# A change to a kernel

A Trainium2 kernel in raw Bass. Each change is traced through the code before it is run; then its result is given, and at the end why.

## The inputs

From the reference program:

~~~python
kernel_name = 'mk_conv_seq_d2_conv_nchw256_r2_a0c261'
~~~

The reference program's inputs, by name, type and shape:

~~~text
x: float32 [8, 128, 64, 64]
L0_conv_sa_wq: float32 [128, 128]
L0_conv_sa_wk: float32 [128, 128]
L0_conv_sa_wv: float32 [128, 128]
L0_conv_sa_wf: float32 [128, 128]
L0_conv_sa_bf: float32 [128]
L0_conv_ca_wq: float32 [128, 128]
L0_conv_ca_wk: float32 [128, 128]
L0_conv_ca_wv: float32 [128, 128]
L0_conv_ca_wf: float32 [128, 128]
L0_conv_ca_bf: float32 [128]
L0_conv_ln_self_g: float32 [128]
L0_conv_ln_self_b: float32 [128]
L0_conv_ln_cross_g: float32 [128]
L0_conv_ln_cross_b: float32 [128]
L0_conv_ffn_w1: float32 [128, 512]
L0_conv_ffn_b1: float32 [512]
L0_conv_ffn_w2: float32 [512, 128]
L0_conv_ffn_b2: float32 [128]
L0_conv_ln_out_g: float32 [128]
L0_conv_ln_out_b: float32 [128]
L1_conv_weight: float32 [128, 128, 3, 3]
L1_conv_gamma: float32 [128]
L1_conv_beta: float32 [128]
~~~

## The kernel

This version passes the check below. Parts that the changes do not touch are left out, as marked.

~~~python
from contextlib import ExitStack
from collections import namedtuple
import concourse.bass as bass
from concourse import mybir
ALU = mybir.AluOpType
ACT = mybir.ActivationFunctionType
AX = mybir.AxisListType
F32 = mybir.dt.float32
F16 = mybir.dt.float16
BF16 = mybir.dt.bfloat16
IMAGES, C, H, W = 8, 128, 64, 64
WIN = 8
TOK = WIN * WIN
HEADS = 8
DH = C // HEADS
STRIPS = H // WIN
ALL = IMAGES * STRIPS
SW = WIN * W
PAIRS = SW // (2 * TOK)
DOWN = 4
LH = H // DOWN
LT = LH * LH
LPAIRS = LT // (2 * TOK)
STRIDE = WIN // DOWN
KP = LH - STRIDE + WIN
KR = KP * WIN
DF = 512
FB = DF // C
VC = 34
MAP = W + 2
TAPS = 9
EPS = 1e-5
QS = DH ** -0.5
CHUNK = 1024
CHUNKS = H * W // CHUNK
RING = 4
LAG = 16
LOW_AFTER = 20
Unit = namedtuple("Unit", "kind no seq at pairs b slot first")
SELF = dict(load=-10.3, q=-7.8, q_hi=-7.6, q_lo=-7.45, q_move=-7.0, k=-6.8, k_hi=-6.6, k_lo=-6.45, k_move=-6.0,
            v=-5.8, v_hi=-5.6, v_lo=-5.45, v_move=-5.0, turn=4.16, turned=4.24, resid=5.2, project=6.2,
            stats=6.5, rstd=6.55, apply=6.9, spread=7.56, spread_out=7.66, store=8.0, pool=8.6)
CROSS = dict(load=-10.3, q=-7.8, q_hi=-7.6, q_lo=-7.45, q_move=-7.0, k_take=-6.9, k_move=-6.0, v_fetch=-5.0,
# ... lines 44 to 47 left out
LOW = dict(make_low=-9.6, q=-8.8, q_hi=-8.65, q_lo=-8.5, q_move=-8.0, k=-7.6, k_hi=-7.4, k_lo=-7.25, k_move=-6.8,
# ... lines 49 to 52 left out
LAST_CONV = dict(conv=15.6, conv_take=15.9, conv_stats=16.2)
def units_in_order():
    row = []
# ... lines 56 to 59 left out
    at, main, first, lows = 0, 0, 0, []
    for kind, no in kinds:
        if lows and at >= lows[0][1]:
            image = lows.pop(0)[0]
            row.append(Unit("low", image, len(row), at, LPAIRS, 2, 0, first))
            at, first = at + LPAIRS, first + LPAIRS
        row.append(Unit(kind, no, len(row), at, PAIRS, main % 2, main % RING, first))
        if kind == "self" and no % STRIPS == STRIPS - 1:
            lows.append((no // STRIPS, at + LOW_AFTER))
        at, main, first = at + PAIRS, main + 1, first + PAIRS
    return row
def stages_in_order(units):
    row = []
    for u in units:
        offsets = {"self": SELF, "cross": CROSS, "low": LOW}[u.kind]
        strip = u.no % STRIPS
        for stage, after in offsets.items():
            if not stage.startswith("conv"):
                row.append((u.at + after, stage, u, None))
            elif strip:
                row.append((u.at + after, stage, u, u.no - 1))
        if u.kind == "cross" and strip == STRIPS - 1:
            for stage, after in LAST_CONV.items():
                row.append((u.at + after, stage, u, u.no))
        for k in range(u.pairs):
            row.append((u.at + k - 1.0, "scores", u, k))
            row.append((u.at + k - 0.98, "exp", u, k))
            row.append((u.at + k - 0.96, "prob_lo", u, k))
            row.append((u.at + k - 1.95, "rough", u, k))
            row.append((u.at + k + 0.5, "weigh", u, k))
    row.sort(key=lambda r: r[0])
    return [r[1:] for r in row]
def attention_conv(nc, x, wq, wk, wv, wf, bias_rows, columns, w1, w2, convw, consts, out):
    units = units_in_order()
    order = stages_in_order(units)
    def numbered(*stages):
        found = {}
        for stage, u, what in order:
            if stage in stages:
                found[stage, u.seq, what] = len(found) + 1
        return found
    proj_no = numbered("q", "k", "v", "kk0", "kk1", "vv0", "vv1")
    turn_no = numbered("turn", "spread", "out")
    hid_no = numbered("h0", "h1", "h2", "h3", "conv")
    y_no = numbered("project")
    qmove_no = numbered("q_move")
# ... lines 106 to 126 left out
        for name, of in (("turn", before_turn), ("spread", before_spread), ("resid", before_resid)):
# ... lines 128 to 140 left out
    for u in units:
        if u.kind != "low":
            in_slot[u.seq] = last.get(("x", u.slot))
            last["x", u.slot] = u
    def pair_no(u, k):
        return u.first + k + 1
    def last_pair(u):
        return u.first + u.pairs
    def walk(stages):
        for stage, u, what in order:
            if stage in stages:
                if what is None:
                    stages[stage](u)
                else:
                    stages[stage](u, what)
    with ExitStack() as ctx:
        def sb(name, shape, dt=F32):
            return ctx.enter_context(nc.sbuf_tensor(name, shape, dt))
        def bank(name):
            return ctx.enter_context(nc.psum_tensor(name, [128, 512], F32))
        def sem(name):
            return ctx.enter_context(nc.semaphore(name))
        self_out = nc.dram_tensor("self_out", (ALL, C, SW), F32, kind="Internal").ap()
        ffn_out = nc.dram_tensor("ffn_out", (IMAGES, C, H * W), F32, kind="Internal").ap()
        values_out = nc.dram_tensor("values_out", (IMAGES, 2, KR, 2 * 4 * PAIRS * VC), F16, kind="Internal").ap()
# ... lines 166 to 168 left out
        columns_sb = sb("columns_sb", [128, 8 + FB])
        gain, shift = columns_sb[:, 0:3], columns_sb[:, 3:6]
        b1_sb, bn_sb = columns_sb[:, 6:6 + FB], columns_sb[:, 6 + FB:8 + FB]
        consts_sb = sb("consts_sb", [128, 128 + 8])
        ident, half_neg, eps = consts_sb[:, 0:128], consts_sb[:, 128:132], consts_sb[:, 132:136]
        convs = sb("convs", [128, TAPS, C], BF16)
        identb = sb("identb", [128, 128], BF16)
        ones2 = sb("ones2", [128, 128], F16)
        brow = sb("brow", [128, 3, PAIRS, C], F16)
        brow_f = sb("brow_f", [1, 3 * C])
        brow_hi = sb("brow_hi", [1, 3 * C], F16)
        brow_lo = sb("brow_lo", [1, 3 * C], F16)
        xin = sb("xin", [128, RING, SW])
        xlow = sb("xlow", [128, LT])
        q_flat = sb("q_flat", [128, 2, 2, PAIRS * TOK], F16)
        k_flat = sb("k_flat", [128, 2, 2, TOK, PAIRS], F16)
        q_flat_low = sb("q_flat_low", [128, 2, 2, LPAIRS * TOK], F16)
        k_flat_low = sb("k_flat_low", [128, 2, 2, TOK, LPAIRS], F16)
        v_flat = sb("v_flat", [128, 2, 4 * PAIRS, VC], F16)
        v_flat_low = sb("v_flat_low", [128, 2, 4 * LPAIRS, VC], F16)
        qs = [sb(f"qs{b}", [128, HEADS, PAIRS, TOK], F16) for b in range(2)]
        qs += [sb("qs2", [128, HEADS, LPAIRS, TOK], F16)]
        ks = [sb(f"ks{b}", [128, HEADS, 2, TOK, PAIRS], F16) for b in range(2)]
        ks += [sb("ks2", [128, HEADS, 2, TOK, LPAIRS], F16)]
        vb = [sb(f"vb{b}", [128, 2, 2, 4 * PAIRS, VC], F16) for b in range(2)]
        vb += [sb("vb2", [128, 2, 2, 4 * LPAIRS, VC], F16)]
        negmax = sb("negmax", [128, 2, 8], BF16)
        prob = sb("prob", [128, 2, 512])
        prob_hi = sb("prob_hi", [128, 2, 512], F16)
        prob_lo = sb("prob_lo", [128, 2, 512], F16)
        rden = sb("rden", [128, 2, 4, 2])
        onorm = sb("onorm", [128, 2, PAIRS, C])
        oT = sb("oT", [128, SW])
        stats = sb("stats", [128, PAIRS, 6])
        mv = sb("mv", [128, PAIRS, 2])
        vareps = sb("vareps", [128, PAIRS])
        rstd = sb("rstd", [128, PAIRS])
        xn = sb("xn", [128, SW])
        stats2 = sb("stats2", [128, PAIRS, 6])
# ... lines 208 to 216 left out
        kvx = sb("kvx", [128, 2, PAIRS, LH * WIN])
        k_image = sb("k_image", [128, 2, 2, 2, PAIRS, KR], F16)
        v_image = sb("v_image", [128, 2, 2, 4 * PAIRS, VC], F16)
        xf = sb("xf", [128, 2, SW])
        hid = sb("hid", [128, 2, SW])
        x2 = sb("x2", [128, 2, SW])
        smap = sb("smap", [128, MAP, MAP], BF16)
        yconv = sb("yconv", [128, IMAGES * H * W], F16)
        ystats = sb("ystats", [128, ALL, 6])
        bnv = sb("bnv", [128, 8])
        def rows_of(t):
            return t.rearrange("p a t -> p (a t)")
        lastx = [rows_of(xin[:, 0:2, :]), rows_of(xin[:, 2:4, :]), rows_of(hid[:, :, :]), rows_of(prob[:, :, :])]
        lasty = [onorm[:, :, :, :].rearrange("p a b t -> p (a b t)"), rows_of(x2[:, :, :])]
        ps_proj, ps_hid, ps_max, ps_s, ps_o, ps_t, ps_y, ps_y2 = (
            bank(n) for n in ("ps_proj", "ps_hid", "ps_max", "ps_s", "ps_o", "ps_t", "ps_y", "ps_y2"))
        s_setup = sem("s_setup")
        s_bias = sem("s_bias")
# ... lines 235 to 241 left out
        s_q_moved = [sem(f"s_q_moved{b}") for b in range(3)]
        s_k_moved = [sem(f"s_k_moved{b}") for b in range(3)]
        s_v_moved = [sem(f"s_v_moved{b}") for b in range(3)]
        s_v_kept = sem("s_v_kept")
# ... lines 246 to 248 left out
        s_proj_hi = sem("s_proj_hi")
        s_proj_lo = sem("s_proj_lo")
        s_k_taken = sem("s_k_taken")
        s_k_image = sem("s_k_image")
# ... lines 253 to 289 left out
        def which(u):
            return 1 if u.kind == "cross" else 0
        def tokens_of(u):
            return xlow[:, :] if u.kind == "low" else xin[:, u.slot, :]
        def flat_q(u):
            return q_flat_low if u.kind == "low" else q_flat
        def flat_k(u):
            return k_flat_low if u.kind == "low" else k_flat
        def flat_v(u):
            return v_flat_low if u.kind == "low" else v_flat
        def image_of(u):
            return u.no if u.kind == "low" else u.no // STRIPS
# ... lines 302 to 309 left out
        setup_loads += [(rows_of(hid[:, :, :])[:, 0:TAPS * C - 1024], convw[:, 1024:TAPS * C])]
        setup_loads += [(wf_sb[64 * h2:64 * h2 + 64, :, :], wf[h2].rearrange("m r n -> r m n")) for h2 in range(2)]
        setup_loads += [(w1_sb[:, :], w1), (w2_sb[:, :, :], w2.rearrange("(b f) n -> f b n", b=FB))]
        @block.sync
        def _(sp):
# ... lines 315 to 317 left out
            def setup_bias():
                sp.wait_ge(s_prep_v, 3)
                for part, src in ((0, brow_hi), (1, brow_lo)):
                    for p in range(PAIRS):
                        sp.dma_start(brow[part:part + 1, :, p, :], src[:, :].rearrange("p (a c) -> p a c", a=3)
                                     ).then_inc(s_brow, 16)
            def load(u):
                if in_slot[u.seq] is not None:
                    sp.wait_ge(s_resid, resid_no["resid", in_slot[u.seq].seq, None])
                if u.kind == "self":
                    sp.dma_start(xin[:, u.slot, :], x[u.no, :, :]).then_inc(s_xin[u.slot], 16)
                else:
                    sp.wait_ge(s_stored[u.no % 2], 16 * (u.no // 2 + 1))
                    sp.dma_start(xin[:, u.slot, :], self_out[u.no, :, :]).then_inc(s_xin[u.slot], 16)
            def move_q(u):
                sp.wait_ge(s_proj_lo, proj_no["q", u.seq, None])
                if same_b[u.seq] is not None:
                    sp.wait_ge(s_s, last_pair(same_b[u.seq]))
                for a in range(2):
                    for w in range(2):
                        for b in range(2):
                            r = 64 * a + 32 * w + 16 * b
                            sp.dma_start(qs[u.b][r:r + 16, :, :, :].rearrange("d h p t -> d h (p t)"),
                                         flat_q(u)[:, w, b, :]).then_inc(s_q_moved[u.b], 16)
            def move_k(u):
                if u.kind == "cross":
                    sp.wait_ge(s_k_taken, u.no + 1)
                else:
                    sp.wait_ge(s_proj_lo, proj_no["k", u.seq, None])
                if same_b[u.seq] is not None:
                    sp.wait_ge(s_s, last_pair(same_b[u.seq]))
                for a in range(2):
                    for w in range(2):
                        for b in range(2):
                            r = 64 * a + 32 * w + 16 * b
                            sp.dma_start(ks[u.b][r:r + 16, :, w, :, :].rearrange("d h t p -> d h (t p)"),
                                         flat_k(u)[:, a, w, :, :].rearrange("c t p -> c (t p)")
                                         ).then_inc(s_k_moved[u.b], 16)
            def move_v(u):
                sp.wait_ge(s_proj_lo, proj_no["v", u.seq, None])
                if same_b[u.seq] is not None:
                    sp.wait_ge(s_pv, last_pair(same_b[u.seq]))
                for w in range(2):
                    r = slice(64 * w, 64 * w + 64)
                    sp.dma_start(vb[u.b][r, w, :, :, :].rearrange("k a j c -> k (a j c)"),
                                 flat_v(u)[r, :, :, :].rearrange("k a j c -> k (a j c)")
                                 ).then_inc(s_v_moved[u.b], 16)
            def keep_v(u):
                sp.wait_ge(s_proj_lo, proj_no["vv1", u.seq, None])
                for w in range(2):
                    src = v_image[:, w, :, :, :].rearrange("k a j c -> k (a j c)")
                    sp.dma_start(values_out[u.no, w, 0:128, :], src).then_inc(s_v_kept, 16)
                    sp.dma_start(values_out[u.no, w, 128:KR, :], src[0:KR - 128, :]).then_inc(s_v_kept, 16)
            def fetch_v(u):
                sp.wait_ge(s_v_kept, 64 * (image_of(u) + 1))
                if same_b[u.seq] is not None:
                    sp.wait_ge(s_pv, last_pair(same_b[u.seq]))
                top = STRIDE * (u.no % STRIPS) * WIN
                for w in range(2):
                    sp.dma_start(vb[u.b][64 * w:64 * w + 64, w, :, :, :].rearrange("k a j c -> k (a j c)"),
                                 values_out[image_of(u), w, top:top + TOK, :]).then_inc(s_v_moved[u.b], 16)
            def store(u):
                sp.wait_ge(s_t_taken, turn_no["spread", u.seq, None])
                sp.dma_start(self_out[u.no, :, :], xa[:, u.no % 2, :]).then_inc(s_stored[u.no % 2], 16)
            def store_out(u):
                sp.wait_ge(s_t_taken, turn_no["out", u.seq, None])
                top = (u.no % STRIPS) * SW
                sp.dma_start(ffn_out[image_of(u), :, top:top + SW], x2[:, u.no % 2, :]
                             ).then_inc(s_x2_stored[u.no % 2], 16)
# ... lines 387 to 389 left out
            def chunk(dram, image, q):
                return dram[image, :, q * CHUNK:(q + 1) * CHUNK]
# ... lines 392 to 404 left out
            def last_store(image, q):
                sp.wait_ge(s_sum, image * CHUNKS + q + 1)
                sp.dma_start(chunk(out, image, q), lastx[q]).then_inc(s_last_out[q], 16)
# ... lines 408 to 420 left out
        def _(pe):
            mm = nc.tensor.matmul
            def project(u, w, stage):
                n = u.pairs * TOK
                src = tokens_of(u).rearrange("c (p w t) -> c w p t", w=2, t=TOK)
                for win in range(2):
                    done = mm(ps_proj[:, win * n:(win + 1) * n], w, src[:, win, :, :], start=True, stop=True,
                              skip_group_check=True)
                done.then_inc(s_proj, 1)
            def proj_free(stage, u):
                if proj_no[stage, u.seq, None] > 1:
                    pe.wait_ge(s_proj_lo, proj_no[stage, u.seq, None] - 1)
            def project_q(u):
                if u.kind == "low":
                    pe.wait_ge(s_xlow, u.no + 1)
                else:
                    pe.wait_ge(s_xin[u.slot], 16 * sum(w.kind != "low" and w.slot == u.slot
                                                       for w in units[:u.seq + 1]))
                proj_free("q", u)
                project(u, wq_sb[:, which(u), :], "q")
            def project_k(u):
                proj_free("k", u)
                project(u, wk_sb[:, 0, :], "k")
            def project_v(u):
                proj_free("v", u)
                src = tokens_of(u)
                for p in range(u.pairs):
                    done = mm(ps_proj[:, C * p:C * p + C], src[:, C * p:C * p + C], wv_sb[:, 0, :],
                              start=True, stop=True, skip_group_check=True)
                done.then_inc(s_proj, 1)
            def image_keys(u, win):
                if win == 0:
                    pe.wait_ge(s_kvx, u.no + 1)
                proj_free(f"kk{win}", u)
                mm(ps_proj[:, :], wk_sb[:, 1, :], kvx[:, win, :, :].rearrange("c p t -> c (p t)"), start=True,
                   stop=True, skip_group_check=True).then_inc(s_proj, 1)
            def image_values(u, half):
                proj_free(f"vv{half}", u)
                for win in range(2):
                    for p in range(2):
                        at = C * (2 * win + p)
                        done = mm(ps_proj[:, at:at + C], kvx[:, win, 2 * half + p, :],
                                  wv_sb[:, 1, :], start=True, stop=True, skip_group_check=True)
                done.then_inc(s_proj, 1)
            def rough_scores(u, k):
                if k == 0:
                    pe.wait_ge(s_q_moved[u.b], 128 * moves[u.seq])
                    pe.wait_ge(s_k_moved[u.b], 128 * moves[u.seq])
                if pair_no(u, k) > 1:
                    pe.wait_ge(s_neg, pair_no(u, k) - 1)
                for h in range(HEADS):
                    j, h2 = h // 2, h % 2
                    done = mm(ps_max[64 * h2:64 * h2 + 64, 128 * j:128 * j + 128], qs[u.b][:, h, k, :],
                              ks[u.b][:, h, :, :, k].rearrange("p w t -> p (w t)"), start=True, stop=True,
                              skip_group_check=True)
                done.then_inc(s_max, 1)
            def scores(u, k):
                if pair_no(u, k) > 1:
                    pe.wait_ge(s_exp, pair_no(u, k) - 1)
                for h in range(HEADS):
                    mm(ps_s[:, TOK * h:TOK * h + TOK], ks[u.b][:, h, :, :, k].rearrange("p w t -> p (w t)"),
                       qs[u.b][:, h, k, :], start=(h == 0), stop=False, skip_group_check=True)
                pe.wait_ge(s_neg, pair_no(u, k))
                for j in range(4):
                    for win in range(2):
                        done = mm(ps_s[64 * win:64 * win + 64, 128 * j:128 * j + 128],
                                  negmax[:, pair_no(u, k) % 2, 2 * j + win:2 * j + win + 1].to_broadcast([128, TOK]),
                                  identb[:, :], start=False, stop=True, skip_group_check=True)
                done.then_inc(s_s, 1)
            def weigh(u, k):
                if k == 0:
                    pe.wait_ge(s_v_moved[u.b], 32 * moves[u.seq])
                pe.wait_ge(s_prob, pair_no(u, k))
                if pair_no(u, k) > 1:
                    pe.wait_ge(s_on, pair_no(u, k) - 1)
                for j in range(4):
                    for n, (pp, part) in enumerate(((prob_hi, 0), (prob_lo, 0), (prob_hi, 1))):
                        done = mm(ps_o[:, 2 * VC * j:2 * VC * j + 2 * VC].rearrange("p (w c) -> p w c", w=2),
                                  pp[:, pair_no(u, k) % 2, 128 * j:128 * j + 128], vb[u.b][:, :, part, 4 * k + j, :],
                                  start=(j == 0 and n == 0), stop=(n == 2), skip_group_check=True)
                done.then_inc(s_pv, 1)
            def turn_free(stage, u):
                if turn_no[stage, u.seq, None] > 1:
                    pe.wait_ge(s_t_taken, turn_no[stage, u.seq, None] - 1)
            def turn_heads(u):
                pe.wait_ge(s_on, last_pair(u))
                turn_free("turn", u)
                for p in range(u.pairs):
                    done = mm(ps_t[:, C * p:C * p + C], onorm[:, u.seq % 2, p, :], ident[:, :], is_transpose=True,
                              start=True, stop=True, skip_group_check=True)
                done.then_inc(s_t, 1)
            def residual(ps, pairs, src, bias):
                for p in range(pairs):
                    mm(ps[:, C * p:C * p + C], src[:, C * p:C * p + C], ident[:, :], is_transpose=True,
                       start=(p == 0), stop=False, skip_group_check=True)
                return mm(ps[:, 0:C * pairs], ones2[:, :], brow[:, bias, 0:pairs, :].rearrange("p a c -> p (a c)"),
                          start=False, stop=False, skip_group_check=True)
            def attention_residual(u):
                if before_resid[u.seq] is not None:
                    pe.wait_ge(s_xn, xn_done[before_resid[u.seq].seq])
                residual(ps_y, u.pairs, tokens_of(u), which(u)).then_inc(s_resid, 1)
            def project_out(u):
                pe.wait_ge(s_t_taken, turn_no["turn", u.seq, None])
                for p in range(u.pairs):
                    done = mm(ps_y[:, C * p:C * p + C], oT[:, C * p:C * p + C], wf_sb[:, which(u), :],
                              start=False, stop=True, skip_group_check=True)
                done.then_inc(s_y, 1)
            def spread(u):
                turn_free("spread", u)
                for p in range(u.pairs):
                    pe.wait_ge(s_xn, xn_done[u.seq] - u.pairs + p + 1)
                    done = mm(ps_t[:, C * p:C * p + C], xn[:, C * p:C * p + C], ident[:, :], is_transpose=True,
                              start=True, stop=True, skip_group_check=True)
                done.then_inc(s_t, 1)
            def hid_free(n):
                if n > 1:
                    pe.wait_ge(s_hid_taken, n - 1)
            def hidden(u, b):
                if b == 0:
                    pe.wait_ge(s_t_taken, turn_no["spread", u.seq, None])
                hid_free(hid_no[f"h{b}", u.seq, None])
                mm(ps_hid[:, :], w1_sb[:, C * b:C * b + C], xf[:, u.no % 2, :], start=True, stop=True,
                   skip_group_check=True).then_inc(s_hid, 1)
            def ffn_residual(u):
                if u.no:
                    pe.wait_ge(s_xn2, PAIRS * u.no)
                residual(ps_y2, PAIRS, xf[:, u.no % 2, :], 2)
            def ffn_out_part(u, b):
                pe.wait_ge(s_hid_taken, hid_no[f"h{b}", u.seq, None])
                for p in range(PAIRS):
                    done = mm(ps_y2[:, C * p:C * p + C], hid[:, b % 2, C * p:C * p + C], w2_sb[:, b, :],
                              start=False, stop=(b == FB - 1), skip_group_check=True)
                done.then_inc(s_f, 1)
            def turn_out(u):
                turn_free("out", u)
                for p in range(PAIRS):
                    pe.wait_ge(s_xn2, PAIRS * u.no + p + 1)
                    done = mm(ps_t[:, C * p:C * p + C], xn2[:, C * p:C * p + C], ident[:, :], is_transpose=True,
                              start=True, stop=True, skip_group_check=True)
                done.then_inc(s_t, 1)
            def conv(u, strip):
                pe.wait_ge(s_t_taken, out_turn[u.no])
                hid_free(conv_hid[strip])
                top = strip % STRIPS * WIN
                for t in range(TAPS):
                    dy, dx = t // 3, t % 3
                    done = mm(ps_hid[:, :].rearrange("p (r w) -> p r w", r=WIN), convs[:, t, :],
                              smap[:, top + dy:top + dy + WIN, dx:dx + W],
                              start=(t == 0), stop=(t == TAPS - 1), skip_group_check=True)
                done.then_inc(s_hid, 1)
            pe.wait_ge(s_setup, 16 * len(setup_loads))
# ... lines 572 to 575 left out
            walk({"q": project_q, "k": project_k, "v": project_v, "rough": rough_scores, "scores": scores,
                  "weigh": weigh, "turn": turn_heads, "resid": attention_residual, "project": project_out,
                  "spread": spread, "h0": lambda u: hidden(u, 0), "h1": lambda u: hidden(u, 1),
                  "h2": lambda u: hidden(u, 2), "h3": lambda u: hidden(u, 3), "resid2": ffn_residual,
                  "f0": lambda u: ffn_out_part(u, 0), "f1": lambda u: ffn_out_part(u, 1),
                  "f2": lambda u: ffn_out_part(u, 2), "f3": lambda u: ffn_out_part(u, 3), "out": turn_out,
                  "conv": conv, "kk0": lambda u: image_keys(u, 0), "kk1": lambda u: image_keys(u, 1),
                  "vv0": lambda u: image_values(u, 0), "vv1": lambda u: image_values(u, 1)})
        @block.scalar
        def _(act):
            activation = nc.scalar.activation
            def q_hi(u):
                act.wait_ge(s_proj, proj_no["q", u.seq, None])
                if before_q[u.seq] is not None:
                    act.wait_ge(s_q_moved[before_q[u.seq].b], 128 * moves[before_q[u.seq].seq])
                n = 2 * u.pairs * TOK
                activation(flat_q(u)[:, :, 0, :], ps_proj[:, 0:n].rearrange("c (w t) -> c w t", w=2), ACT.Identity,
                           scale=QS).then_inc(s_proj_hi, 1)
            def k_hi(u):
                act.wait_ge(s_proj, proj_no["k", u.seq, None])
                if before_k[u.seq] is not None:
                    act.wait_ge(s_k_moved[before_k[u.seq].b], 128 * moves[before_k[u.seq].seq])
                n = 2 * u.pairs * TOK
                activation(flat_k(u)[:, 0, :, :, :].rearrange("c w t p -> c w p t"),
                           ps_proj[:, 0:n].rearrange("c (w p t) -> c w p t", w=2, t=TOK), ACT.Identity
                           ).then_inc(s_proj_hi, 1)
            def v_hi(u):
                act.wait_ge(s_proj, proj_no["v", u.seq, None])
                if u.kind == "self" and before_v[u.seq] is not None:
                    act.wait_ge(s_v_moved[before_v[u.seq].b], 32 * moves[before_v[u.seq].seq])
                n = u.pairs * C
                activation(flat_v(u)[:, 0, :, 0:32], ps_proj[:, 0:n].rearrange("k (j d) -> k j d", d=32), ACT.Identity
                           ).then_inc(s_proj_hi, 1)
            def kk_hi(u, win):
                act.wait_ge(s_proj, proj_no[f"kk{win}", u.seq, None])
                if win == 0 and u.no >= 2:
                    act.wait_ge(s_k_taken, STRIPS * (u.no - 1))
                activation(k_image[:, u.no % 2, 0, win, :, 0:128], ps_proj[:, :].rearrange("c (p t) -> c p t", p=PAIRS),
                           ACT.Identity).then_inc(s_proj_hi, 1)
            def vv_hi(u, half):
                act.wait_ge(s_proj, proj_no[f"vv{half}", u.seq, None])
                if half == 0 and u.no:
                    act.wait_ge(s_v_kept, 64 * u.no)
                activation(v_image[:, :, 0, 8 * half:8 * half + 8, 0:32],
                           ps_proj[:, :].rearrange("k (w j d) -> k w j d", w=2, d=32), ACT.Identity
                           ).then_inc(s_proj_hi, 1)
            def exponentials(u, k):
                act.wait_ge(s_s, pair_no(u, k))
                activation(prob[:, pair_no(u, k) % 2, :], ps_s[:, :], ACT.Exp)
                activation(prob_hi[:, pair_no(u, k) % 2, :], ps_s[:, :], ACT.Exp).then_inc(s_exp, 1)
            def take_turned(u):
                act.wait_ge(s_t, turn_no["turn", u.seq, None])
                if y_no["project", u.seq, None] > 1:
                    act.wait_ge(s_y, y_no["project", u.seq, None] - 1)
                n = u.pairs * C
                src = ps_t[:, 0:n].rearrange("p (a h t) -> p a h t", h=2, t=TOK)
                to = oT[:, 0:n].rearrange("p (a w t) -> p a w t", w=2, t=TOK)
                for win in range(2):
                    for h2 in range(2):
                        done = activation(to[64 * h2:64 * h2 + 64, :, win, :], src[64 * win:64 * win + 64, :, h2, :],
                                          ACT.Identity)
                done.then_inc(s_t_taken, 1)
            def take_spread(u):
# ... lines 639 to 652 left out
                m = which(u)
                activation(to, ps_t[:, 0:u.pairs * C], ACT.Identity, bias=shift[:, m:m + 1],
                           scale=gain[:, m:m + 1]).then_inc(s_t_taken, 1)
            def take_hidden(u, b):
                act.wait_ge(s_hid, hid_no[f"h{b}", u.seq, None])
                if FB * u.no + b >= 2:
                    act.wait_ge(s_f, FB * u.no + b - 1)
                activation(hid[:, b % 2, :], ps_hid[:, :], ACT.Relu, bias=b1_sb[:, b:b + 1]).then_inc(s_hid_taken, 1)
            def take_out(u):
# ... lines 662 to 664 left out
                src = ps_t[:, :].rearrange("p (v r w) -> p v r w", v=WIN, r=WIN)
                activation(x2[:, u.no % 2, :].rearrange("p (r v w) -> p v r w", r=WIN, v=WIN), src, ACT.Identity,
                           bias=shift[:, 2:3], scale=gain[:, 2:3])
                strip = u.no % STRIPS
# ... lines 669 to 673 left out
            def take_conv(u, strip):
                act.wait_ge(s_hid, conv_hid[strip])
                activation(yconv[:, strip * SW:strip * SW + SW], ps_hid[:, :], ACT.Identity).then_inc(s_hid_taken, 1)
            for to, src in setup_loads[1::2]:
                act.dma_start(to, src).then_inc(s_setup, 16)
# ... lines 679 to 696 left out
            for n in range(IMAGES * CHUNKS):
                if n >= 2:
                    act.wait_ge(s_sum, n - 1)
                activation(lasty[n % 2], yconv[:, n * CHUNK:n * CHUNK + CHUNK], ACT.Identity,
                           bias=bnv[:, 6:7], scale=bnv[:, 4:5]).then_inc(s_affine, 1)
        @block.vector
        def _(dve):
            v = nc.vector
            def q_lo(u):
                dve.wait_ge(s_proj_hi, proj_no["q", u.seq, None])
                n = 2 * u.pairs * TOK
                v.scalar_tensor_tensor(out=flat_q(u)[:, :, 1, :], in0=ps_proj[:, 0:n].rearrange("c (w t) -> c w t", w=2),
                                       scalar=QS, in1=flat_q(u)[:, :, 0, :], op0=ALU.mult, op1=ALU.subtract
                                       ).then_inc(s_proj_lo, 1)
            def k_lo(u):
                dve.wait_ge(s_proj_hi, proj_no["k", u.seq, None])
                n = 2 * u.pairs * TOK
                v.tensor_tensor(flat_k(u)[:, 1, :, :, :].rearrange("c w t p -> c w p t"),
                                ps_proj[:, 0:n].rearrange("c (w p t) -> c w p t", w=2, t=TOK),
                                flat_k(u)[:, 0, :, :, :].rearrange("c w t p -> c w p t"), ALU.subtract
                                ).then_inc(s_proj_lo, 1)
            def v_lo(u):
                dve.wait_ge(s_proj_hi, proj_no["v", u.seq, None])
                n = u.pairs * C
                v.tensor_tensor(flat_v(u)[:, 1, :, 0:32], ps_proj[:, 0:n].rearrange("k (j d) -> k j d", d=32),
                                flat_v(u)[:, 0, :, 0:32], ALU.subtract).then_inc(s_proj_lo, 1)
            def kk_lo(u, win):
                dve.wait_ge(s_proj_hi, proj_no[f"kk{win}", u.seq, None])
                v.tensor_tensor(k_image[:, u.no % 2, 1, win, :, 0:128],
                                ps_proj[:, :].rearrange("c (p t) -> c p t", p=PAIRS),
                                k_image[:, u.no % 2, 0, win, :, 0:128], ALU.subtract).then_inc(s_proj_lo, 1)
            def vv_lo(u, half):
                dve.wait_ge(s_proj_hi, proj_no[f"vv{half}", u.seq, None])
                v.tensor_tensor(v_image[:, :, 1, 8 * half:8 * half + 8, 0:32],
                                ps_proj[:, :].rearrange("k (w j d) -> k w j d", w=2, d=32),
                                v_image[:, :, 0, 8 * half:8 * half + 8, 0:32], ALU.subtract).then_inc(s_proj_lo, 1)
            def maxima(u, k):
                dve.wait_ge(s_max, pair_no(u, k))
                v.tensor_reduce(negmax[:, pair_no(u, k) % 2, :], ps_max[:, :].rearrange("p (a t) -> p a t", t=TOK), AX.X,
                                ALU.max, negate=True).then_inc(s_neg, 1)
            def normalise(u, k):
                dve.wait_ge(s_pv, pair_no(u, k))
                blocks = ps_o[:, 0:8 * VC].rearrange("p (j w c) -> p j w c", j=4, w=2)
                r2 = rden[:, pair_no(u, k) % 2, :, :]
                v.reciprocal(r2, blocks[:, :, :, 32]).then_inc(s_rden, 1)
                dve.wait_ge(s_rden, pair_no(u, k))
                for h2 in range(2):
                    r = slice(64 * h2, 64 * h2 + 64)
                    done = v.tensor_tensor(
                        onorm[r, u.seq % 2, k, :].rearrange("p (w j d) -> p j w d", w=2, j=4),
                        blocks[r, :, :, DH * h2:DH * h2 + DH],
                        r2[r, :, :].unsqueeze(3).to_broadcast([64, 4, 2, DH]), ALU.mult)
                done.then_inc(s_on, 1)
            def stats_of(u):
                n = y_no["project", u.seq, None]
                dve.wait_ge(s_y, n)
                for p in range(u.pairs):
                    done = v.bn_stats(stats[:, p, :], ps_y[:, C * p:C * p + C])
                done.then_inc(s_stats, 1)
                dve.wait_ge(s_stats, n)
                for p in range(u.pairs):
                    done = v.bn_aggr(mv[:, p, :], stats[:, p, :])
                done.then_inc(s_mv, 1)
            def apply_to(u):
                if before_spread[u.seq] is not None:
                    dve.wait_ge(s_t, turn_no["spread", before_spread[u.seq].seq, None])
                dve.wait_ge(s_rstd, y_no["project", u.seq, None])
                for p in range(u.pairs):
                    v.tensor_scalar(xn[:, C * p:C * p + C], ps_y[:, C * p:C * p + C], mv[:, p, 0:1],
                                    rstd[:, p:p + 1], ALU.subtract, ALU.mult).then_inc(s_xn, 1)
            def stats2_of(u):
                dve.wait_ge(s_f, FB * u.no + FB)
                for p in range(PAIRS):
                    done = v.bn_stats(stats2[:, p, :], ps_y2[:, C * p:C * p + C])
                done.then_inc(s_stats2, 1)
                dve.wait_ge(s_stats2, u.no + 1)
                for p in range(PAIRS):
                    done = v.bn_aggr(mv2[:, p, :], stats2[:, p, :])
                done.then_inc(s_mv2, 1)
            def apply2_to(u):
                if u.no:
                    dve.wait_ge(s_t, out_turn[u.no - 1])
                dve.wait_ge(s_rstd2, u.no + 1)
                for p in range(PAIRS):
                    v.tensor_scalar(xn2[:, C * p:C * p + C], ps_y2[:, C * p:C * p + C], mv2[:, p, 0:1],
                                    rstd2[:, p:p + 1], ALU.subtract, ALU.mult).then_inc(s_xn2, 1)
            def pool(u):
                dve.wait_ge(s_t_taken, turn_no["spread", u.seq, None])
                if u.no:
                    dve.wait_ge(s_pooled, u.no)
                v.tensor_reduce(colsum[:, :], xa[:, u.no % 2, :].rearrange("p (a f) -> p a f", f=DOWN), AX.X,
                                ALU.add).then_inc(s_colsum, 1)
                dve.wait_ge(s_colsum, u.no + 1)
                if u.no % STRIPS == 0 and u.no:
                    dve.wait_ge(s_xlow, u.no // STRIPS)
                v.tensor_reduce(low_sum[:, u.no % STRIPS, :].rearrange("p (w c) -> p w c", c=2),
                                colsum[:, :].rearrange("p (w r c) -> p w c r", r=DOWN, c=2), AX.X,
                                ALU.add).then_inc(s_pooled, 1)
            def make_low(u):
                dve.wait_ge(s_pooled, u.no * STRIPS + STRIPS)
                if u.no:
                    dve.wait_ge(s_resid, resid_no["resid", units_by["low", u.no - 1].seq, None])
                q = LH // WIN
                for wi in range(q):
                    done = v.tensor_scalar(
                        xlow[:, :].rearrange("p (a b s t) -> p a b s t", a=q, b=q, s=4)[:, wi, :, :, :],
                        low_sum[:, 4 * wi:4 * wi + 4, :].rearrange("p s (b t) -> p b s t", b=q),
                        1.0 / (DOWN * DOWN), None, ALU.mult)
                done.then_inc(s_xlow, 1)
# ... lines 806 to 817 left out
                                src[:, q * wi + wj, :, :, r, :])
                done.then_inc(s_kv0, 1)
                dve.wait_ge(s_kv0, u.no + 1)
                v.tensor_copy(kvpad[:, 0:LH, LH:KP], kvpad[:, 0:LH, 0:KP - LH]).then_inc(s_kv, 1)
            def conv_stats(u, strip):
                dve.wait_ge(s_hid_taken, conv_hid[strip])
                v.bn_stats(ystats[:, strip, :], yconv[:, strip * SW:strip * SW + SW]).then_inc(s_ystats, 1)
            dve.wait_ge(s_bias, 16)
            v.tensor_copy(brow_hi[:, :], brow_f[:, :]).then_inc(s_prep_v, 1)
            dve.wait_ge(s_prep_v, 1)
            v.memset(brow[:, :, :, :], 0.0)
            v.memset(ones2[:, :], 0.0).then_inc(s_prep_v, 1)
            dve.wait_ge(s_prep_v, 2)
            v.memset(ones2[0:2, :], 1.0)
            v.tensor_tensor(brow_lo[:, :], brow_f[:, :], brow_hi[:, :], ALU.subtract).then_inc(s_prep_v, 1)
            for b in range(3):
                v.memset(ks[b][:, :, :, :, :], 0.0)
            dve.wait_ge(s_setup, 16 * len(setup_loads))
            v.tensor_copy(identb[:, :], ident[:, :]).then_inc(s_prep_v, 1)
            dve.wait_ge(s_prep_v, 4)
            dve.wait_ge(s_prep_g, 2)
            walk({"q_lo": q_lo, "k_lo": k_lo, "v_lo": v_lo, "rough": maxima, "weigh": normalise, "stats": stats_of,
                  "apply": apply_to, "stats2": stats2_of, "apply2": apply2_to, "pool": pool, "make_low": make_low,
                  "pad": pad_low, "conv_stats": conv_stats, "kk0_lo": lambda u: kk_lo(u, 0),
                  "kk1_lo": lambda u: kk_lo(u, 1), "vv0_lo": lambda u: vv_lo(u, 0),
                  "vv1_lo": lambda u: vv_lo(u, 1)})
            dve.wait_ge(s_ystats, ALL)
            v.bn_aggr(bnv[:, 0:2], ystats[:, :, :].rearrange("p a b -> p (a b)")).then_inc(s_bn, 1)
            dve.wait_ge(s_bnr, 2)
            v.tensor_tensor(bnv[:, 4:5], bnv[:, 3:4], bn_sb[:, 0:1], ALU.mult).then_inc(s_bnab, 1)
            dve.wait_ge(s_bnab, 1)
            v.tensor_tensor(bnv[:, 5:6], bnv[:, 0:1], bnv[:, 4:5], ALU.mult).then_inc(s_bnab, 1)
            dve.wait_ge(s_bnab, 2)
            v.tensor_tensor(bnv[:, 6:7], bn_sb[:, 1:2], bnv[:, 5:6], ALU.subtract).then_inc(s_bnab, 1)
            for n in range(IMAGES * CHUNKS):
                q = n % CHUNKS
# ... lines 854 to 857 left out
        def _(pool):
            g = nc.gpsimd
            def inv_sqrt(var, var_eps, to, pairs, count, mv_done, var_done, rstd_done):
                pool.wait_ge(mv_done, count)
                g.tensor_tensor(var_eps[:, 0:pairs], var[:, 0:pairs, 1], eps[:, 0:pairs], ALU.add
                                ).then_inc(var_done, 1)
                pool.wait_ge(var_done, count)
                g.tensor_tensor(to[:, 0:pairs], var_eps[:, 0:pairs], half_neg[:, 0:pairs], ALU.pow
                                ).then_inc(rstd_done, 1)
            def split_prob(u, k):
                pool.wait_ge(s_exp, pair_no(u, k))
                i = pair_no(u, k) % 2
                g.tensor_tensor(prob_lo[:, i, :], prob[:, i, :], prob_hi[:, i, :], ALU.subtract).then_inc(s_prob, 1)
            def rstd_of(u):
                inv_sqrt(mv, vareps, rstd, u.pairs, y_no["project", u.seq, None], s_mv, s_var, s_rstd)
            def rstd2_of(u):
                inv_sqrt(mv2, vareps2, rstd2, PAIRS, u.no + 1, s_mv2, s_var2, s_rstd2)
            def expand(u):
                pool.wait_ge(s_kv, u.no + 1)
                if u.no:
                    pool.wait_ge(s_proj, proj_no["vv1", units_by["low", u.no - 1].seq, None])
                for win in range(2):
                    for p in range(PAIRS):
                        left = STRIDE * (2 * p + win)
                        done = g.tensor_copy(kvx[:, win, p, :].rearrange("c (r t) -> c r t", r=LH),
                                             kvpad[:, :, left:left + WIN])
                done.then_inc(s_kvx, 1)
            def wrap_keys(u):
                pool.wait_ge(s_proj_lo, proj_no["kk1", u.seq, None])
                k = k_image[:, u.no % 2, :, :, :, :].rearrange("c a w p t -> c (a w p) t")
                g.tensor_copy(k[:, :, 128:KR], k[:, :, 0:KR - 128]).then_inc(s_k_image, 1)
            def take_keys(u):
                pool.wait_ge(s_k_image, image_of(u) + 1)
                if before_k[u.seq] is not None:
                    pool.wait_ge(s_k_moved[before_k[u.seq].b], 128 * moves[before_k[u.seq].seq])
                top = STRIDE * (u.no % STRIPS) * WIN
                k = k_image[:, image_of(u) % 2, :, :, :, top:top + TOK]
                g.tensor_copy(k_flat[:, :, :, :, :].rearrange("c a w t p -> c (a w) p t"),
                              k.rearrange("c a w p t -> c (a w) p t")).then_inc(s_k_taken, 1)
            g.memset(smap[:, :, :], 0.0)
            for t in (v_image, vb[0], vb[1], vb[2]):
                g.memset(t[:, :, :, :, :], 0.0)
            for t in (v_flat, v_flat_low):
                last_set = g.memset(t[:, :, :, :], 0.0)
            last_set.then_inc(s_prep_g, 1)
            pool.wait_ge(s_prep_g, 1)
            g.memset(v_image[:, :, 0, :, 32:33], 1.0)
            g.memset(v_flat[:, 0, :, 32:33], 1.0)
            g.memset(v_flat_low[:, 0, :, 32:33], 1.0).then_inc(s_prep_g, 1)
            pool.wait_ge(s_setup, 16 * len(setup_loads))
            walk({"prob_lo": split_prob, "rstd": rstd_of, "rstd2": rstd2_of, "expand": expand, "k_wrap": wrap_keys,
                  "k_take": take_keys})
            pool.wait_ge(s_bn, 1)
# ... lines 911 to 913 left out
def kernel(**inputs):
# ... lines 915 to 919 left out
    both = lambda name: np.stack([L0["sa_" + name], L0["ca_" + name]])
    by_dim = lambda w: w.reshape(2, C, HEADS, DH).transpose(0, 1, 3, 2).reshape(2, C, C)
    consts = np.zeros((128, 136), np.float32)
    consts[:, 0:128] = np.eye(128)
    consts[:, 128:132] = -0.5
    consts[:, 132:136] = EPS
    arrays = {
        "x": a["x"].reshape(IMAGES, C, STRIPS, WIN, W // WIN, WIN).transpose(0, 2, 1, 4, 3, 5
                                                                             ).reshape(IMAGES * STRIPS, C, SW),
        "wq": by_dim(both("wq")), "wk": by_dim(both("wk")), "wv": both("wv"),
        "wf": both("wf").reshape(2, HEADS // 2, 2, DH, C).transpose(2, 0, 1, 3, 4).reshape(2, 2, C // 2, C),
        "bias_rows": np.stack([L0["sa_bf"], L0["ca_bf"], L0["ffn_b2"]]).reshape(1, 3 * C),
        "columns": np.concatenate([
# ... lines 933 to 939 left out
    }
    nc = bacc.Bacc("TRN2", target_bir_lowering=False, num_devices=1)
    maps, args = {}, {}
    for name, t in arrays.items():
        t = np.ascontiguousarray(t)
        maps["in_" + name] = t
        args[name] = nc.dram_tensor("in_" + name, t.shape, F32, kind="ExternalInput").ap()
    out = nc.dram_tensor("out_0", (IMAGES, C, H * W), F32, kind="ExternalOutput").ap()
# ... lines 948 to 951 left out
~~~

## The check

Each version is built for the chip and then run in the instruction-level simulator with its race detector on. The run must end, and the outputs must be finite and agree with the reference within bounds. A version can fail by a data race, a semaphore race, a deadlock, NaN or inf, wrong values, a read of memory that it has not written, or a refusal by the build. The simulator fills memory that was never written with NaN and refuses most reads of bytes that still belong to an earlier tile.

## Change 1, to the kernel above

~~~diff
--- before.py
+++ after.py
@@ -181,15 +181,15 @@
         xin = sb("xin", [128, RING, SW])
         xlow = sb("xlow", [128, LT])
         q_flat = sb("q_flat", [128, 2, 2, PAIRS * TOK], F16)
-        k_flat = sb("k_flat", [128, 2, 2, TOK, PAIRS], F16)
+        k_flat = sb("k_flat", [128, 2, 2, PAIRS * TOK], F16)
         q_flat_low = sb("q_flat_low", [128, 2, 2, LPAIRS * TOK], F16)
-        k_flat_low = sb("k_flat_low", [128, 2, 2, TOK, LPAIRS], F16)
+        k_flat_low = sb("k_flat_low", [128, 2, 2, LPAIRS * TOK], F16)
         v_flat = sb("v_flat", [128, 2, 4 * PAIRS, VC], F16)
         v_flat_low = sb("v_flat_low", [128, 2, 4 * LPAIRS, VC], F16)
         qs = [sb(f"qs{b}", [128, HEADS, PAIRS, TOK], F16) for b in range(2)]
         qs += [sb("qs2", [128, HEADS, LPAIRS, TOK], F16)]
-        ks = [sb(f"ks{b}", [128, HEADS, 2, TOK, PAIRS], F16) for b in range(2)]
-        ks += [sb("ks2", [128, HEADS, 2, TOK, LPAIRS], F16)]
+        ks = [sb(f"ks{b}", [128, HEADS, PAIRS, TOK], F16) for b in range(2)]
+        ks += [sb("ks2", [128, HEADS, LPAIRS, TOK], F16)]
         vb = [sb(f"vb{b}", [128, 2, 2, 4 * PAIRS, VC], F16) for b in range(2)]
         vb += [sb("vb2", [128, 2, 2, 4 * LPAIRS, VC], F16)]
         negmax = sb("negmax", [128, 2, 8], BF16)
@@ -336,7 +336,7 @@
                 for a in range(2):
                     for w in range(2):
                         for b in range(2):
-                            r = 64 * a + 32 * w + 16 * b
+                            r = 64 * w + 32 * a + 16 * b
                             sp.dma_start(qs[u.b][r:r + 16, :, :, :].rearrange("d h p t -> d h (p t)"),
                                          flat_q(u)[:, w, b, :]).then_inc(s_q_moved[u.b], 16)
             def move_k(u):
@@ -349,10 +349,9 @@
                 for a in range(2):
                     for w in range(2):
                         for b in range(2):
-                            r = 64 * a + 32 * w + 16 * b
-                            sp.dma_start(ks[u.b][r:r + 16, :, w, :, :].rearrange("d h t p -> d h (t p)"),
-                                         flat_k(u)[:, a, w, :, :].rearrange("c t p -> c (t p)")
-                                         ).then_inc(s_k_moved[u.b], 16)
+                            r = 64 * w + 32 * a + 16 * b
+                            sp.dma_start(ks[u.b][r:r + 16, :, :, :].rearrange("d h p t -> d h (p t)"),
+                                         flat_k(u)[:, a, w, :]).then_inc(s_k_moved[u.b], 16)
             def move_v(u):
                 sp.wait_ge(s_proj_lo, proj_no["v", u.seq, None])
                 if same_b[u.seq] is not None:
@@ -470,16 +469,19 @@
                     pe.wait_ge(s_neg, pair_no(u, k) - 1)
                 for h in range(HEADS):
                     j, h2 = h // 2, h % 2
-                    done = mm(ps_max[64 * h2:64 * h2 + 64, 128 * j:128 * j + 128], qs[u.b][:, h, k, :],
-                              ks[u.b][:, h, :, :, k].rearrange("p w t -> p (w t)"), start=True, stop=True,
-                              skip_group_check=True)
+                    for win in range(2):
+                        r, at = slice(64 * win, 64 * win + 64), 128 * j + 64 * win
+                        done = mm(ps_max[64 * h2:64 * h2 + 64, at:at + 64], qs[u.b][r, h, k, :],
+                                  ks[u.b][r, h, k, :], start=True, stop=True, skip_group_check=True)
                 done.then_inc(s_max, 1)
             def scores(u, k):
                 if pair_no(u, k) > 1:
                     pe.wait_ge(s_exp, pair_no(u, k) - 1)
                 for h in range(HEADS):
-                    mm(ps_s[:, TOK * h:TOK * h + TOK], ks[u.b][:, h, :, :, k].rearrange("p w t -> p (w t)"),
-                       qs[u.b][:, h, k, :], start=(h == 0), stop=False, skip_group_check=True)
+                    for win in range(2):
+                        r = slice(64 * win, 64 * win + 64)
+                        mm(ps_s[r, TOK * h:TOK * h + TOK], ks[u.b][r, h, k, :], qs[u.b][r, h, k, :],
+                           start=(h == 0), stop=False, skip_group_check=True)
                 pe.wait_ge(s_neg, pair_no(u, k))
                 for j in range(4):
                     for win in range(2):
@@ -596,8 +598,7 @@
                 if before_k[u.seq] is not None:
                     act.wait_ge(s_k_moved[before_k[u.seq].b], 128 * moves[before_k[u.seq].seq])
                 n = 2 * u.pairs * TOK
-                activation(flat_k(u)[:, 0, :, :, :].rearrange("c w t p -> c w p t"),
-                           ps_proj[:, 0:n].rearrange("c (w p t) -> c w p t", w=2, t=TOK), ACT.Identity
+                activation(flat_k(u)[:, 0, :, :], ps_proj[:, 0:n].rearrange("c (w t) -> c w t", w=2), ACT.Identity
                            ).then_inc(s_proj_hi, 1)
             def v_hi(u):
                 act.wait_ge(s_proj, proj_no["v", u.seq, None])
@@ -711,10 +712,8 @@
             def k_lo(u):
                 dve.wait_ge(s_proj_hi, proj_no["k", u.seq, None])
                 n = 2 * u.pairs * TOK
-                v.tensor_tensor(flat_k(u)[:, 1, :, :, :].rearrange("c w t p -> c w p t"),
-                                ps_proj[:, 0:n].rearrange("c (w p t) -> c w p t", w=2, t=TOK),
-                                flat_k(u)[:, 0, :, :, :].rearrange("c w t p -> c w p t"), ALU.subtract
-                                ).then_inc(s_proj_lo, 1)
+                v.tensor_tensor(flat_k(u)[:, 1, :, :], ps_proj[:, 0:n].rearrange("c (w t) -> c w t", w=2),
+                                flat_k(u)[:, 0, :, :], ALU.subtract).then_inc(s_proj_lo, 1)
             def v_lo(u):
                 dve.wait_ge(s_proj_hi, proj_no["v", u.seq, None])
                 n = u.pairs * C
@@ -830,8 +829,6 @@
             dve.wait_ge(s_prep_v, 2)
             v.memset(ones2[0:2, :], 1.0)
             v.tensor_tensor(brow_lo[:, :], brow_f[:, :], brow_hi[:, :], ALU.subtract).then_inc(s_prep_v, 1)
-            for b in range(3):
-                v.memset(ks[b][:, :, :, :, :], 0.0)
             dve.wait_ge(s_setup, 16 * len(setup_loads))
             v.tensor_copy(identb[:, :], ident[:, :]).then_inc(s_prep_v, 1)
             dve.wait_ge(s_prep_v, 4)
@@ -892,7 +889,7 @@
                     pool.wait_ge(s_k_moved[before_k[u.seq].b], 128 * moves[before_k[u.seq].seq])
                 top = STRIDE * (u.no % STRIPS) * WIN
                 k = k_image[:, image_of(u) % 2, :, :, :, top:top + TOK]
-                g.tensor_copy(k_flat[:, :, :, :, :].rearrange("c a w t p -> c (a w) p t"),
+                g.tensor_copy(k_flat[:, :, :, :].rearrange("c a w (p t) -> c (a w) p t", t=TOK),
                               k.rearrange("c a w p t -> c (a w) p t")).then_inc(s_k_taken, 1)
             g.memset(smap[:, :, :], 0.0)
             for t in (v_image, vb[0], vb[1], vb[2]):
~~~

### Trace

1. The diff, hunk by hunk.
 - Declarations: `k_flat`, `k_flat_low` lose the (TOK, PAIRS) split and become [128, 2, 2, pairs*TOK]; `ks` loses its window axis and becomes [128, HEADS, pairs, TOK].
 - `move_q`: destination row becomes `r = 64 * w + 32 * a + 16 * b`; `qs`, `s_q_moved`.
 - `move_k`: same row formula, plain (p t) copy; `ks`, `s_k_moved`.
 - `rough_scores`: one K=128, N=128 matmul per head becomes two K=64, N=64 matmuls per head; bank `ps_max`, `s_max`.
 - `scores`: one K=128, M=128 matmul per head becomes two K=64, M=64 ones; bank `ps_s`.
 - `k_hi`, `k_lo`: flat (w t) views; `ps_proj`, `s_proj_hi`, `s_proj_lo`.
 - VectorE setup: the zeroing of `ks[b]` is removed.
 - `take_keys`: destination view of `k_flat` is split as (p t).

2. Declarations. Here PAIRS = 512/128 = 4, LPAIRS = 256/128 = 2. A `ks` buffer goes from 8*2*64*4*2 = 8192 bytes per partition to 8*4*64*2 = 4096. `k_flat` keeps 2*2*256 elements. Space only shrinks.

3. Does the new row layout still compute the same products? For w=0 the rows are a=0: 0 and 16, a=1: 32 and 48; for w=1 they are 64, 80, 96, 112. `qs` gets `flat_q(u)[:, w, b, :]`, `ks` gets `flat_k(u)[:, a, w, :]`. Rows 0 to 63 hold q part b against k part a for the four (a, b) combinations of window 0, and rows 64 to 127 the same for window 1. Summing 64 rows gives (q_hi+q_lo)(k_hi+k_lo) for one window. The eight blocks of 16 tile all 128 rows. `by_dim` lays channels out as d*8+h, so the 128-partition source and the [16, 8, n] destination walk the same order, with n = 256 or 128. Values agree.

4. Do the counts still match? Both moves issue 2*2*2 = 8 copies of 16, which is 128, and PE waits `128 * moves[u.seq]`. `move_k` still waits on `s_proj_lo` or `s_k_taken`, and on `s_s` of the previous user of the slot. The last PE read of `ks` in `scores` precedes the `.then_inc(s_s, 1)` matmul, and the Trainium skill on TensorE says matmuls start and complete in program order. This reuse is closed.

5. Is the removed memset needed? Previously a window's `ks` rows were filled for one w only, and the other w half was zero from the memset. Now `ks[u.b][r:r + 16, :, :, :]` covers every head, pair and token, so the eight copies write every byte before `pe.wait_ge(s_k_moved...)` passes. The memset carried no increment; the `s_prep_v` thresholds 1, 2, 3 and 4 keep their four increments. Nothing is left unwritten.

6. `k_hi`: n = 2*4*64 = 512 for self and 256 for low; "c (w t) -> c w t" gives [128, 2, 256] or [128, 2, 128], equal to the `flat_k` part. `project` writes window win at `win * n` in (p t) order, so p and t agree with the new flat order. `k_lo` has the same shapes, one PSUM input and one fp16 SBUF input. `take_keys` splits 256 into p=4, t=64 and merges (a w), whose strides 512 and 256 merge evenly; its source is unchanged. These are fine.

7. `scores`, by hand. h=0, win=0: stationary rows 0-63, output `ps_s[0:64, 0:64]`, start; win=1: rows 64-127, output `ps_s[64:128, 0:64]`, start. Does the second start clear the first's bits? The zero region is the bank times the written quadrants: 0 and 1 for the first, 2 and 3 for the second. So each start is first in its own quadrants. For h=7 the columns are 448 to 511, start false, bits clear, overwrite. The `negmax` matmuls then add in columns already written. Accumulation is right. The two windows are, however, different row tiles writing one bank; here the quadrants differ. AWS's wording in the Trainium skill's PSUM page forbids the same bank, while its measured collision names bank times quadrant, so this place alone is uncertain.

8. `rough_scores`, by hand. h=0: j=0, h2=0. win=0: `r` = 0:64, so row tile 0, output `ps_max[0:64, 0:64]`. win=1: `r` = 64:128, so row tile 64, output `ps_max[0:64, 64:128]`. h=1: h2=1, outputs `ps_max[64:128, 0:64]` and `ps_max[64:128, 64:128]`. h=7: j=3, outputs at columns 384 and 448 of partitions 64 to 127. All values are disjoint and complete: 4*2*64 = 512 columns on both halves, each start overwriting its own region, nothing accumulating.

9. Are the win=0 and win=1 matmuls of one head ordered against each other in time? They stand next to each other on the PE queue with no wait between; only the last one of the pair increments `s_max`. They occupy disjoint row groups (rows 0-63 and 64-127 of the array) and the same column group, and both write quadrants 0 and 1 (for h2=0) of bank `ps_max`. The Trainium skill's TensorE page says matmuls on distinct row groups run concurrently, starting about 4 ns apart. Start and completion order does not keep their writes apart.

10. Does anything excuse this overlap? The PSUM page states that different row tiles may not access one bank at the same time, that software must order them, and that two TensorE writes from different row tiles of one tiling mode into one bank and quadrant raise `PSUM_COLLISION`, measured at 4 or more fp32 columns per matmul. These write 64 columns. Disjoint columns do not help, since a bank in a partition is one RAM. `pe.wait_ge(s_neg, ...)` orders the pair against VectorE's reading of the previous pair, not its two matmuls against each other. No line closes the question.

11. Did the kernel before the change meet this? Its printed matmuls use all 128 rows: `qs[u.b][:, h, k, :]`, `identb[:, :]`, and even the two-row bias goes through `ones2[:, :]` with zeros on the other 126 rows. With all row groups in use no two matmuls run as separate row tiles. The old zero half of `ks` served that purpose; the change introduces the first row tiles.

12. Weighing. Layout, counts, first writes, capacity and accumulation close. The fault left open is the unordered pair in `rough_scores`, met at the first pair of the first unit, with `scores` as a weaker second instance in different quadrants. The forecast is a PSUM bank conflict between unordered TensorE writes, reported as a data race; the remaining doubt is whether the detector models concurrent row tiles, since the arithmetic itself comes out right.

Verdict before the run: it fails with a data race (chance of passing: 30 in 100).

### Result

The version failed with a data race.

~~~text
PsumBankConflict: PSUM bank conflict (core 0): PE WRITE(ps_max) and the earlier PE WRITE(ps_max) both use PSUM bank 2, partitions 0-31, and nothing orders them: the earlier instruction is PE instruction #13 and engine PE is only synchronized with PE instructions through #10. PSUM collision: two Tensor Engine matmuls from different row tiles (stationary operands at SBUF partitions 0 and 64, tiling mode 64x64) write the same PSUM bank quadrant (partitions 0-63 and 0-63) without ordering. The PE array runs different row tiles of one tiling mode concurrently; on trn2 this is NRT error 1004 (PSUM_COLLISION) at 4 or more fp32 columns per matmul and silently wrong sums at 1-2 columns.
Prior Instruction I-4098 :  PE Matmult wait:S[s_k_moved0]>=128 out=[dt.float32@ps_max_set:[[512, 64], [1, 64]]] in=[dt.float16@ks0_set:[[2048, 64], [1, 64]], dt.float16@qs0_set:[[2048, 64], [1, 64]]] start_tensor_calc=True stop_tensor_calc=True tile_size=(64, 64) tile_position=(0, 0) 
Current Instruction I-4099 :  PE Matmult out=[dt.float32@ps_max_set+64:[[512, 64], [1, 64]]] in=[dt.float16@ks0_set+131072:[[2048, 64], [1, 64]], dt.float16@qs0_set+131072:[[2048, 64], [1, 64]]] start_tensor_calc=True stop_tensor_calc=True tile_size=(64, 64) tile_position=(64, 0) 
~~~

## Trying a fix

Steps 9 and 10 found it: PE instruction #13, I-4098, is the `win=0` matmul at row tile 0, and I-4099 its `win=1` partner at row tile 64, both in `ps_max`, partitions 0-63. The repair must give each row tile its own quadrants, since no bank is free.

~~~diff
--- before.py
+++ after.py
@@ -469,8 +469,7 @@
                     pe.wait_ge(s_neg, pair_no(u, k) - 1)
                 for h in range(HEADS):
-                    j, h2 = h // 2, h % 2
                     for win in range(2):
-                        r, at = slice(64 * win, 64 * win + 64), 128 * j + 64 * win
-                        done = mm(ps_max[64 * h2:64 * h2 + 64, at:at + 64], qs[u.b][r, h, k, :],
+                        r = slice(64 * win, 64 * win + 64)
+                        done = mm(ps_max[r, TOK * h:TOK * h + TOK], qs[u.b][r, h, k, :],
                                   ks[u.b][r, h, k, :], start=True, stop=True, skip_group_check=True)
                 done.then_inc(s_max, 1)
@@ -484,9 +483,10 @@
                            start=(h == 0), stop=False, skip_group_check=True)
                 pe.wait_ge(s_neg, pair_no(u, k))
-                for j in range(4):
+                for h in range(HEADS):
                     for win in range(2):
-                        done = mm(ps_s[64 * win:64 * win + 64, 128 * j:128 * j + 128],
-                                  negmax[:, pair_no(u, k) % 2, 2 * j + win:2 * j + win + 1].to_broadcast([128, TOK]),
-                                  identb[:, :], start=False, stop=True, skip_group_check=True)
+                        r = slice(64 * win, 64 * win + 64)
+                        done = mm(ps_s[r, TOK * h:TOK * h + TOK],
+                                  negmax[r, pair_no(u, k) % 2, h:h + 1].to_broadcast([TOK, TOK]),
+                                  identb[r, r], start=False, stop=True, skip_group_check=True)
                 done.then_inc(s_s, 1)
             def weigh(u, k):
~~~

Window 0 now writes only partitions 0-63 and window 1 only 64-127, in `ps_max` and `ps_s` alike. `maxima` still reduces eight groups of 64, now one per head, and the bias matmuls read `negmax` at partition 64*win+token, column h, through a 64-row identity block. The semaphore counts stay. The remaining risk is how the simulator treats two starts in one bank's different quadrants, and the order of the row tiles behind one increment; a pass is likely. Chance of passing: 84 in 100.

The patched version passed the check.

The run confirms that the pair no longer conflicts and the outputs still agree; the patched version was not run on a chip. The patch cures the reported fault and keeps the halved `ks`; in `rough_scores`, as in `scores`, two row tiles still share a bank, now in different quadrants. It gives up the eight full-row bias matmuls for sixteen of 64 rows, and neither hunk was tested alone. The cause's "must give each row tile its own quadrants" is too strong: a semaphore wait between the two would order them too.

## Why change 1 failed

The deciding rule is in the message: two TensorE writes from different row tiles of one tiling mode may not meet in one bank and quadrant, and software has to keep them apart. A chip would be harmed: the message gives error 1004 at 4 or more fp32 columns per matmul, and these write 64. Before the change each head's product was one full-row matmul, so there was no second row tile.

The trace in hindsight. The forecast was right: steps 9 and 10 decided it, and step 12 placed it at the first pair, as the message does.

Step 9 has one false detail: "only the last one of the pair increments `s_max`". `done.then_inc(s_max, 1)` stands after the head loop, so only the last of 16 matmuls (h=7, win=1) increments it. The conclusion is unaffected.

Step 12 doubted that the detector models row tiles; the message settles that. Step 7's doubt about `scores` is settled for the checker alone: the patched version keeps its product matmuls, whose row tiles share a bank in different quadrants, and passes. Step 4 took `moves` and `same_b` on trust, since the lines that build them are left out; the run did not turn on them.

To carry over. When a full-row matmul is split into row tiles by slicing its operands' partitions, check that no two matmuls of different row tiles of one tiling mode write the same PSUM bank and quadrant with nothing to order them; disjoint columns are not enough.
